# A change to a kernel

A Trainium2 kernel in raw Bass. Each change is traced through the code before it is run; then its result is given, and at the end why.

## The inputs

The reference program's inputs, by name, type and shape:

~~~text
x: float32 [8, 256, 512]
ctx_2048: float32 [8, 256, 512]
L0_xattn_ssm_kernel: float32 [32, 512]
L0_xattn_D: float32 [32]
L0_ffn_w1: float32 [2048, 512]
L0_ffn_b1: float32 [2048]
L0_ffn_w2: float32 [512, 2048]
L0_ffn_b2: float32 [512]
L1_xattn_context_lens: int32 [1]
L1_xattn_Wq: float32 [512, 512]
L1_xattn_bq: float32 [512]
L1_xattn_gq: float32 [512]
L1_xattn_Wk: float32 [512, 512]
L1_xattn_bk: float32 [512]
L1_xattn_gk: float32 [512]
L1_xattn_Wv: float32 [512, 512]
L1_xattn_bv: float32 [512]
L1_xattn_Wk_img: float32 [512, 512]
L1_xattn_bk_img: float32 [512]
L1_xattn_gk_img: float32 [512]
L1_xattn_Wv_img: float32 [512, 512]
L1_xattn_bv_img: float32 [512]
L1_xattn_Wo: float32 [512, 512]
L1_xattn_bo: float32 [512]
L1_ffn_wa: float32 [512, 16]
L1_ffn_rg: float32 [16, 512, 256]
L1_ffn_rgb: float32 [16, 256]
L1_ffn_rw1: float32 [16, 512, 256]
L1_ffn_rb1: float32 [16, 256]
L1_ffn_rw2: float32 [16, 256, 512]
L1_ffn_rb2: float32 [16, 512]
L1_ffn_sg: float32 [2, 512, 256]
L1_ffn_sgb: float32 [2, 256]
L1_ffn_sw1: float32 [2, 512, 256]
L1_ffn_sb1: float32 [2, 256]
L1_ffn_sw2: float32 [2, 256, 512]
L1_ffn_sb2: float32 [2, 512]
~~~

## The kernel

This version passes the check below. Parts that the changes do not touch are left out, as marked.

~~~python
from contextlib import ExitStack, contextmanager
import numpy as np
import concourse.bass as bass
from concourse import mybir
from concourse.alu_op_type import AluOpType as ALU
ACT = mybir.ActivationFunctionType
AX = mybir.AxisListType
F32 = mybir.dt.float32
BF16 = mybir.dt.bfloat16
I32 = mybir.dt.int32
U32 = mybir.dt.uint32
P = 128
B, S, D = 8, 256, 512
TOK = B * S
NT = TOK // P
DC = D // P
TPB = S // P
FF = 2048
# ... lines 19 to 27 left out
class Link:
    def __init__(self, engine, sem):
        self.engine, self.sem, self.start, self.n, self.i, self.per = engine, sem, 0, 0, None, 0
    def at(self):
        return self.start + self.n if self.i is None else self.i * self.per + (self.start + self.n)
    def __call__(self, instruction, wait=True):
        instruction.then_inc(self.sem, 1)
        self.n += 1
        if wait:
            self.engine.wait_ge(self.sem, self.at())
    @contextmanager
    def loop(self, count, per):
        self.start, self.n, self.per = self.start + self.n, 0, per
        with self.engine.Fori(0, count) as i:
            self.i = i
            yield i
        assert self.n == per, f"{self.n} steps in the loop's body"
        self.start, self.n, self.i = self.start + count * per, 0, None
def pair_at(i):
    return i * HD0 - i * (i - 1) // 2
class Kernel:
    def __init__(self, nc, ins, out, scratch, ctx):
        self.nc, self.ins, self.out, self.scratch = nc, ins, out, scratch
        sb = lambda name, shape, dt: ctx.enter_context(nc.sbuf_tensor(name, shape, dt))
        self.x = None
        self.ident = sb("ident", [P, P], F32)
        self.ident_b = sb("ident_b", [P, P], BF16)
        self.reverse = sb("reverse", [P, P], F32)
        self.ones = sb("ones", [P, P], F32)
        self.small = sb("small", [P, 8], F32)
        self.pow_half = sb("pow_half", [P, NT], F32)
        self.vectors = sb("vectors", [P, 24], F32)
        self.w1T = self.w2T = None
        self.open_semaphores, self.semaphores = ExitStack(), []
    def semaphore(self, name):
        self.semaphores.append(self.open_semaphores.enter_context(self.nc.semaphore(name)))
        return self.semaphores[-1]
# ... lines 65 to 70 left out
def stage_constants_and_ternary_weights(k):
    nc = k.nc
    W = FF * D // P
    HALF = 1024
    with ExitStack() as ctx:
        sb = lambda name, shape, dt: ctx.enter_context(nc.sbuf_tensor(name, shape, dt))
# ... lines 77 to 85 left out
        sem = k.semaphore
# ... lines 87 to 92 left out
        copied_even, dve_step = sem("w_copied_even"), sem("w_dve")
# ... lines 94 to 96 left out
        def group(wi, g):
            for j in range(HALF // P):
                col = g * HALF + j * P
# ... lines 100 to 137 left out
        def _(act):
            act.wait_ge(made, CONSTANTS)
            for wi in range(2):
                for h in range(2):
                    act.wait_ge(loaded[wi][h], 16)
                    half = slice(h * W // 2, (h + 1) * W // 2)
                    act.activation(tern[wi][:, half], raw[wi][:, half], ACT.Abs,
                                   accum_out=total[:, wi, h:h + 1]).then_inc(abs_summed, 1)
                act.wait_ge(inv_ready, wi + 1)
                act.activation(raw[wi][:, :], raw[wi][:, :], ACT.Identity, bias=k.small[:, 2:3],
                               scale=inv[:, wi:wi + 1]).then_inc(scaled, 1)
# ... lines 149 to 195 left out
def stage_transposes(k, ctxT, qT):
    nc = k.nc
    with ExitStack() as ctx:
        sb = lambda name, shape, dt: ctx.enter_context(nc.sbuf_tensor(name, shape, dt))
# ... lines 200 to 202 left out
        mean = sb("t_mean", [P, NT], F32)
        var = sb("t_var", [P, NT], F32)
        diff = sb("t_diff", [P, NT], F32)
        rstd = sb("t_rstd", [P, NT], F32)
        ps = [ctx.enter_context(nc.psum_tensor(f"ps_tr{i}", [P, D], F32)) for i in range(4)]
        sem = k.semaphore
        c_loaded = [sem(f"t_c{i}") for i in range(4)]
        c_used, transposed, evacuated = sem("t_cused"), sem("t_transposed"), sem("t_evac")
        var_ready, rstd_ready, xn_ready, dve_step = sem("t_var"), sem("t_rstd"), sem("t_xn"), sem("t_dve")
# ... lines 212 to 214 left out
        def _(sp):
            with sp.Fori(0, NT // 4) as i:
                for j in range(4):
                    sp.wait_ge(c_used, i * 4 + (j + 1))
                    sp.dma_start(c_in[j][:, :], c_dram[bass.ds(i * (4 * P) + j * P, P), :]).then_inc(c_loaded[j], 16)
# ... lines 220 to 239 left out
        def _(act):
            act.sem_inc(evacuated, 4)
            for n, dst in enumerate((ctxT, qT)):
                with act.Fori(0, NT // 4) as i:
                    for j in range(4):
                        act.wait_ge(transposed, i * 4 + (NT * n + j + 1))
                        act.activation(dst[:, :, bass.ds(i * (4 * P) + j * P, P)],
                                       ps[j][:, :].rearrange("p (c t) -> p c t", c=DC), ACT.Copy).then_inc(evacuated, 1)
        @block.vector
        def _(dve):
            link = Link(dve, dve_step)
            for t in range(NT):
                link(dve.bn_stats(stats[:, t, :], k.x[:, t, :]), wait=False)
            dve.wait_ge(dve_step, NT)
            mean_var(link, dve, stats, mean[:, :], var[:, :], diff[:, :], LN_EPS)
            dve.sem_inc(var_ready, 1)
            dve.wait_ge(rstd_ready, 1)
# ... lines 257 to 263 left out
        def _(pool):
            pool.wait_ge(var_ready, 1)
            pool.tensor_tensor(rstd[:, :], var[:, :], k.pow_half[:, :], ALU.pow).then_inc(rstd_ready, 1)
def stage_long_conv(k, ctxT, qT, outT):
    nc = k.nc
    BP = B * PAIRS
    with ExitStack() as ctx:
        sb = lambda name, shape, dt: ctx.enter_context(nc.sbuf_tensor(name, shape, dt))
# ... lines 272 to 275 left out
        sem = k.semaphore
# ... lines 277 to 292 left out
        def _(pool):
            with pool.Fori(0, H0 // 2) as i:
                for p in range(2):
                    pool.wait_ge(conv_done, i * 2 + (p + 1))
                    for c in range(HD0):
                        n = HD0 - c
                        at = i * (2 * HD0) + (p * HD0 + c)
# ... lines 300 to 318 left out
        def _(dve):
            dve.sem_inc(y_read, 2)
            with dve.Fori(0, H0 // 2) as i:
                for p in range(2):
                    dve.wait_ge(conv_done, i * 2 + (p + 3))
                    y = Y[p][:, :, 0:BP].rearrange("p c (b n) -> p c b n", b=B)
                    for c in range(HD0):
                        n = HD0 - c
                        at = i * (2 * HD0) + (p * HD0 + c)
                        dve.tensor_tensor(prod[p][:, :, :, c:, c], y[:, :, :, pair_at(c):pair_at(c) + n],
                                          q4[:, :, :, bass.ds(at, 1)].broadcast_to([P, DC, B, n]), ALU.mult)\
                           .then_inc(prod_ready, 1)
                        if n > 1:
                            last = dve.tensor_tensor(prod[p][:, :, :, c, c + 1:],
                                                     y[:, :, :, pair_at(c) + 1:pair_at(c) + n],
                                                     q4[:, :, :, bass.ds(at + 1, n - 1)], ALU.mult)
                            last.then_inc(prod_ready, 1)
                    per = 2 * HD0 - 1
                    dve.wait_ge(prod_ready, i * (2 * per) + (p + 1) * per)
                    dve.sem_inc(y_read, 1)
                    dve.tensor_reduce(o4[:, :, :, bass.ds(i * (2 * HD0) + p * HD0, HD0)], prod[p][:, :, :, :, :],
                                      AX.X, ALU.add).then_inc(reduced, 1)
def known(n):
    return isinstance(n, int)
def mean_var(link, dve, stats, mean, var, tmp, eps):
    link(dve.tensor_tensor(mean, stats[:, :, 1], stats[:, :, 4], ALU.add))
    link(dve.tensor_scalar(mean, mean, 0.5, None, ALU.mult))
    link(dve.tensor_tensor(tmp, stats[:, :, 1], stats[:, :, 4], ALU.subtract))
    link(dve.tensor_tensor(tmp, tmp, tmp, ALU.mult))
# ... lines 348 to 354 stand in the diff
        part = [sb(f"e_part{i}", [P, DC, P], F32) for i in range(4)]
        stats = sb("e_stats", [P, NT, 6], F32)
        hi, lo, var, tmp, r1 = (sb(f"e_{n}", [P, NT], F32) for n in ("hi", "lo", "var", "tmp", "r1"))
        ps = [ctx.enter_context(nc.psum_tensor(f"ps_e{i}", [P, D], F32)) for i in range(4)]
# ... lines 359 to 365 stand in the diff
            for dst, name, n in ((b1, "L0_ffn_b1", FF), (b2, "L0_ffn_b2", D)):
                sp.dma_start(dst[:, :], broadcast_rows(k.ins[name], n)).then_inc(b_loaded, 16)
            sp.wait_ge(b_loaded, 32)
        @block.scalar
        def _(act):
            with act.Fori(0, NT // 4) as i:
                for j in range(4):
                    act.wait_ge(transposed, i * 4 + (j + 1))
# ... lines 374 to 379 stand in the diff
        def _(pe):
            pe.sem_inc(transposed, 4)
            with pe.Fori(0, NT // 4) as i:
                for j in range(4):
                    pe.wait_ge(staged, i * 4 + (j + 1))
                    pe.wait_ge(added, i * 4 + (j + 1))
                    for c in range(DC):
                        last = pe.matmul(ps[j][:, c * P:(c + 1) * P], part[j][:, c, :], k.reverse[:, :], start=True, stop=True)
                    last.then_inc(transposed, 1)
        @block.vector
        def _(dve):
            link = Link(dve, dve_step)
            dve.sem_inc(added, 4)
            with dve.Fori(0, NT // 4) as i:
                for j in range(4):
                    t = bass.ds(i * 4 + j, 1)
                    dve.wait_ge(transposed, i * 4 + (j + 5))
                    dve.tensor_tensor(k.x[:, t, :], k.x[:, t, :], ps[j][:, :].unsqueeze(1), ALU.add).then_inc(added, 1)
                    dve.wait_ge(added, i * 4 + (j + 5))
                    dve.bn_stats(stats[:, t, :], k.x[:, t, :]).then_inc(seen, 1)
                    dve.tensor_reduce(hi[:, t], k.x[:, t, :], AX.X, ALU.max).then_inc(seen, 1)
                    dve.tensor_reduce(lo[:, t], k.x[:, t, :], AX.X, ALU.min).then_inc(seen, 1)
            dve.wait_ge(seen, 3 * NT)
            mean_var(link, dve, stats, mean[:, :], var[:, :], tmp[:, :], 0.0)
            link(dve.tensor_scalar(var[:, :], var[:, :], 1.0 + LN_EPS, LN_EPS * LN_EPS, ALU.mult, ALU.add))
            dve.sem_inc(var_ready, 1)
            link(dve.tensor_tensor(hi[:, :], hi[:, :], mean[:, :], ALU.subtract))
            link(dve.tensor_tensor(lo[:, :], mean[:, :], lo[:, :], ALU.subtract))
            link(dve.tensor_tensor(hi[:, :], hi[:, :], lo[:, :], ALU.max))
            dve.wait_ge(r_ready, 1)
            link(dve.tensor_tensor(hi[:, :], hi[:, :], r1[:, :], ALU.mult))
            link(dve.tensor_scalar(hi[:, :], hi[:, :], ACT_EPS, None, ALU.max))
            link(dve.reciprocal(tmp[:, :], hi[:, :]))
# ... lines 413 to 419 stand in the diff
        scaled = [sb(f"f_scaled{i}", [P, D], F32) for i in range(2)]
        qa = [sb(f"f_qa{i}", [P, D], BF16) for i in range(2)]
        qaT = [sb(f"f_qaT{i}", [P, DC, P], BF16) for i in range(2)]
        h = [sb(f"f_h{i}", [P, FF], F32) for i in range(2)]
# ... lines 424 to 474 stand in the diff
                link(dve.tensor_scalar(col(p, DEQUANT), col(p, AMAX), 1.0 / 127.0, k.small[:, 1:2], ALU.mult, ALU.mult), wait=False)
            def round_h(t, p):
                dve.wait_ge(h_scaled, t + 1)
                dve.tensor_scalar(qb[p][:, :], h[p][:, :], ROUND, None, ALU.subtract).then_inc(qb_ready, 1)
            def add_y(t, p):
                dve.wait_ge(y_psum, t + 1)
                dve.wait_ge(biased, t + 1)
# ... lines 482 to 519 stand in the diff
                    act.wait_ge(squared, t)
                act.activation(squares[:, :], h[p][:, :], ACT.Square, accum_out=col(p, SQUARE_SUM)).then_inc(squared, 1)
                act.wait_ge(squared, t + 1)
                act.activation(col(p, VAR), col(p, SQUARE_SUM), ACT.Identity, scale=1.0 / FF, bias=k.small[:, 3:4]).then_inc(var_ready, 1)
# ... lines 524 to 564 stand in the diff
            with pool.Fori(0, NT // 2 - 1) as i:
                for p in range(2):
                    step(i * 2 + p, p)
            for n in range(NT - 2, NT):
                step(n, n % 2)
        @block.tensor
        def _(pe):
            def transpose_qa(t, p):
                pe.wait_ge(qa_ready, t + 1)
                if not known(t) or t:
                    pe.wait_ge(qaT_ready, t)
# ... lines 576 to 589 stand in the diff
                for g in range(2):
                    if not known(t) or t:
                        pe.wait_ge(qbT_ready[g], t)
                    for c in range(8):
                        last = pe.transpose(psQ[g][:, c, :], qb[p][:, (8 * g + c) * P:(8 * g + c + 1) * P], k.ident_b[:, :])
                    last.then_inc(qbT_psum, 1)
            def down(t, p):
                if not known(t) or t:
                    pe.wait_ge(y_added, t)
                for c in range(FC):
                    if c % 8 == 0:
                        pe.wait_ge(qbT_ready[c // 8], t + 1)
                    last = pe.matmul(psY[:, :], qbT[p][:, c, :], k.w2T[:, c * D:(c + 1) * D],
# ... lines 603 to 625 stand in the diff
UNITS = HEADS // 2
VC = HD + 1
ROWS = {"bq": 0, "gq": 4, "bk": 8, "gk": 12, "sgb": 16, "sb1": 20}
SCORE_SCALE = float(HD) ** -0.5
def broadcast_rows(src, n):
    return bass.AP(tensor=src.tensor, offset=0, ap=[[0, P], [1, n]])
def three_products(pe, out, stationary, moving, first=True, last=True):
    for n, (a, b) in enumerate(((0, 0), (0, 1), (1, 0))):
        instruction = pe.matmul(out, stationary[a], moving[b], start=first and n == 0, stop=last and n == 2)
# ... lines 635 to 640 left out
def spread_on_diagonals(dve, k, diag, r):
    for t in range(TPB):
        last = dve.tensor_scalar(diag[:, t, :], k.ident[:, :], r[:, t:t + 1], None, ALU.mult)
# ... lines 644 to 646 left out
def stage_keys_values(k, ctxT, kw, vw, qw, ow, vectors, vbias, ks, v_hi, v_lo, x_mean, x_rstd, sel):
    nc = k.nc
    with ExitStack() as ctx:
        sb = lambda name, shape, dt: ctx.enter_context(nc.sbuf_tensor(name, shape, dt))
# ... lines 651 to 669 left out
        sem = lambda name: k.semaphore(("k_" + name))
        c_high, c_low, k_psum, v_psum, squared, sum_psum, var_ready, r_ready, diag_ready, r_psum = (
            sem(n) for n in ("ch", "cl", "kp", "vp", "sq", "sp", "vr", "rr", "di", "rp"))
        normed, k_high, k_low, v_full, v_high = (sem(n) for n in ("norm", "kh", "kl", "vf", "vh"))
        stacked, w_loaded = [sem("st0"), sem("st1")], [sem("wl0"), sem("wl1")]
        w_high, w_low, rows_zeroed, rows_loaded, rows_turned, vectors_ready, dve_step, b_loaded, stat_done, x_var_ready, sel_set = (
            sem(n) for n in ("wh", "wlo", "rz", "rl", "rt", "ve", "dve", "bl", "sd", "xv", "sel"))
        block = ctx.enter_context(nc.Block())
        at = lambda b: bass.ds(b * S, S)
# ... lines 679 to 682 left out
        def batches(engine, step, last=B - 1, beside=lambda b: None):
# ... lines 684 to 708 left out
            def step(b, p):
                pool.wait_ge(var_ready, b + 1)
                pool.tensor_tensor(r[:, :], v[:, :], k.pow_half[:, 0:TPB], ALU.pow).then_inc(r_ready, 1)
# ... lines 712 to 715 left out
        def _(sp):
            def step(b, p):
                sp.wait_ge(k_low, b + 1)
                for j, part in enumerate((k_hi[p], k_lo[p]) * 2):
                    rows = ks[bass.ds(b, 1), j * HD:(j + 1) * HD, :, :, :].rearrange("o d h c s -> (o h) d (c s)")
                    sp.dma_start(rows, part[:, :, :].rearrange("p c s -> p (c s)")).then_inc(stacked[p], 16)
# ... lines 722 to 732 left out
            sp.dma_start(vbias[:, :], broadcast_rows(k.ins["L1_xattn_bv_img"], D)).then_inc(b_loaded, 16)
# ... lines 734 to 742 left out
        def _(act):
            def split_context(b, p):
                act.activation(c_hi[p][:, :, :], ctxT[:, :, at(b)], ACT.Copy).then_inc(c_high, 1)
            def step(b, p):
                if exists(b):
                    squares(b, p)
                if exists(b - 1):
                    high(b - 1, 1 - p)
                if exists(b):
                    products(b, p)
            def squares(b, p):
# ... lines 754 to 758 left out
                for c in range(DC):
                    bias = vectors[:, ROWS["bk"] + c:ROWS["bk"] + c + 1]
                    act.activation(u[p][:, c, :], psK[c // 2][:, c % 2, :], ACT.Identity, bias=bias).then_inc(squared, 1)
                    act.activation(sq[:, c, :], psK[c // 2][:, c % 2, :], ACT.Square, bias=bias).then_inc(squared, 1)
            def products(b, p):
                for t in range(2):
                    act.wait_ge(v_full, b * 2 + (t + 1))
                    act.activation(vtile(v_hi, b, t), heads(vf[t][:, :]), ACT.Copy).then_inc(v_high, 1)
# ... lines 767 to 769 left out
            def high(b, p):
                act.wait_ge(normed, b * DC + DC)
                act.wait_ge(stacked[p], stack_count(b, p))
                act.activation(k_hi[p][:, :, :], kn[:, :, :], ACT.Copy).then_inc(k_high, 1)
            def split_weights(n):
                act.wait_ge(w_loaded[n % 2], 16 * (n // 2 + 1))
                act.activation(split[n][:, 0, :, :], raw[n % 2][:, :, :], ACT.Copy).then_inc(w_high, 1)
# ... lines 777 to 787 left out
            def step(b, p):
                if exists(b - 1):
                    normalise(b - 1, 1 - p)
                if exists(b):
                    products(b, p)
                    for t in range(TPB):
                        tile = bass.ds(b * TPB + t, 1)
                        dve.bn_stats(stats[:, tile, :], k.x[:, tile, :]).then_inc(stat_done, 1)
# ... lines 796 to 869 left out
            def step(b, p):
                if exists(b):
                    keys(b, p)
                if exists(b - 1):
                    spread(b - 1)
                if exists(b):
                    values(b, p, 0)
                    values(b, p, 1)
                    sums(b)
# ... lines 879 to 882 left out
def stage_attention(k, ks, v_hi, v_lo, qw, ow, vectors, x_mean, x_rstd, sel, stats):
    nc = k.nc
    with ExitStack() as ctx:
        sb = lambda name, shape, dt: ctx.enter_context(nc.sbuf_tensor(name, shape, dt))
# ... lines 887 to 909 left out
        sem = lambda name: k.semaphore(("at_" + name))
        b_loaded, dve_step, maxes_zeroed, stat_done = (sem(n) for n in ("bl", "dve", "mz", "sd"))
# ... lines 912 to 921 left out
        one = lambda a, t: a[:, bass.ds(t, 1)]
# ... lines 923 to 927 left out
        def steps(engine, step, link=None, per=0):
            for b in range(-2, 2):
                for u in range(UNITS):
                    step(b, b % 2, u)
            with (link.loop((B - 4) // 2, per) if link else engine.Fori(0, (B - 4) // 2)) as i:
                for p in range(2):
                    for u in range(UNITS):
                        step(i * 2 + (p + 2), p, u)
            for b in range(B - 2, B + 1):
                for u in range(UNITS):
                    step(b, b % 2, u)
# ... lines 939 to 941 left out
            def step(b, p, u):
                if u == 2 and in_q(b, 1):
                    if not known(b) or b >= 1:
                        sp.wait_ge(st_psum, b * G)
                    sp.dma_start(kb[1 - p][:, :, :, :], ks[bass.ds(b + 1, 1), :, :, :, :].rearrange("o p h c s -> (o p) h c s"))\
                      .then_inc(k_loaded[1 - p], 16)
                if u == 3 and in_q(b, 1):
                    for j, part in enumerate((q_hi, q_hi, q_lo, q_lo)):
                        if j % 2 == 0:
                            sp.wait_ge((q_high, q_low)[j // 2], b + 2)
                        for h in range(HC):
                            sp.dma_start(qs[1 - p][j * HD:(j + 1) * HD, h, :, :], part[h * HD:(h + 1) * HD, :, :])\
                              .then_inc(stacked[1 - p], 16)
# ... lines 955 to 960 left out
            def step(b, p, u):
                if u == 5 and in_q(b, 2):
                    for t in range(2):
                        pool.wait_ge(xn_ready, b * 2 + (4 + t + 1))
                        pool.tensor_tensor(xtile(b * 2 + (4 + t)), xtile(b * 2 + (4 + t)), bo[:, :].unsqueeze(1), ALU.add)\
                            .then_inc(biased, 1)
                if u == 0 and in_q(b, 1):
                    pool.wait_ge(var_ready, b + 2)
                    pool.tensor_tensor(r[:, :], v[:, :], k.pow_half[:, 0:TPB], ALU.pow).then_inc(r_ready, 1)
                if in_g(b, u, 0):
                    g = b * G + u
                    pool.wait_ge(p_high, g + 1)
                    pool.tensor_tensor(pl[u % 4][:, :, :, :], pf[u % 2][:, :, :, :], ph[u % 4][:, :, :, :], ALU.subtract)\
                        .then_inc(p_low, 1)
            steps(pool, step)
        @block.scalar
        def _(act):
            def biased_and_squared(q, c):
# ... lines 979 to 981 left out
                bias = vectors[:, ROWS["bq"] + c:ROWS["bq"] + c + 1]
# ... lines 983 to 1198 left out
FE = 256
# ... lines 1200 to 1209 left out
def stage_router(k, stats, xaff, sgu, sd, sel, gu_bias, down_bias, shared_bias):
    nc = k.nc
    with ExitStack() as ctx:
        sb = lambda name, shape, dt: ctx.enter_context(nc.sbuf_tensor(name, shape, dt))
        two = lambda name, shape, dt: [sb(f"{name}{i}", shape, dt) for i in range(2)]
        wa = sb("r_wa", [P, DC, E_N], F32)
        mean, var, tmp, rstd = (sb(f"r_{n}", [P, NT], F32) for n in ("mean", "var", "tmp", "rstd"))
# ... lines 1217 to 1222 left out
        bias = (gu_bias, down_bias, shared_bias)
# ... lines 1224 to 1226 left out
        w_loaded, w_high = [k.semaphore(f"r_w{i}") for i in range(6)], k.semaphore("r_whi")
# ... lines 1228 to 1230 left out
        sem = lambda name: k.semaphore(("r_" + name))
        wa_loaded, dve_step, var_ready, rstd_ready, xn_ready, added, x_psum, xT_ready, x_high, x_low, logits, exped = (
            sem(n) for n in ("wa", "dve", "var", "rstd", "xn", "add", "xp", "xT", "xh", "xl", "log", "ex"))
# ... lines 1234 to 1372 left out
def stage_route_and_shared(k, xaff, sgu, sd, shared_bias, W, expert, token, target, weight):
    nc = k.nc
    with ExitStack() as ctx:
        sb = lambda name, shape, dt: ctx.enter_context(nc.sbuf_tensor(name, shape, dt))
# ... lines 1377 to 1384 left out
        before = sb("s_before", [P, P], F32)
# ... lines 1386 to 1408 left out
        sem = lambda name: k.semaphore(("s_" + name))
        consts, both_ready, counted, dve_step, slots_ready, scattered = (sem(n) for n in ("co", "bo", "ct", "dve", "sl", "sc"))
        gu_psum, gelu_done, y_full, y_high, y_low, d_psum, d_added = (
# ... lines 1412 to 1575 left out
        def _(act):
# ... lines 1577 to 1584 left out
            for i in range(CH):
                for e in range(SH_N):
# ... lines 1587 to 1589 left out
                    for f in range(F2):
                        last = act.activation(gf[e][:, f, :], psG[e][:, f, :], ACT.Gelu,
                                              bias=k.vectors[:, ROWS["sgb"] + 2 * e + f:ROWS["sgb"] + 2 * e + f + 1])
# ... lines 1593 to 1602 left out
        def _(pe):
            def up(i, p, e):
                for ps, m in ((psG, 0), (psU, 1)):
                    for f in range(F2):
                        for c in range(DC):
                            col = c * FE + f * P
                            last = three_products(pe, ps[e][:, f, :], [sgu[:, s, e, m, col:col + P] for s in range(2)],
                                                  [xT[p][:, :, h, c * P:(c + 1) * P] for h in range(2)], c == 0, c == DC - 1)
                last.then_inc(gu_psum, 1)
# ... lines 1612 to 1624 left out
            def step(i, p):
                pe.wait_ge(xT_loaded[p], (i + 1 - p) * 8 + 8 if not known(i) else (i // 2 + 1) * 16)
                for e in range(SH_N):
                    pe.wait_ge(y_full, i * SH_N + (e - 1))
                    up(i, p, e)
                down(i - 1)
# ... lines 1631 to 1646 left out
def stage_experts(k, W, sel, gu_bias, down_bias, expert, token, target, weight):
    nc = k.nc
    with ExitStack() as ctx:
        sb = lambda name, shape, dt: ctx.enter_context(nc.sbuf_tensor(name, shape, dt))
# ... lines 1651 to 1659 left out
        psY = [ctx.enter_context(nc.psum_tensor(f"ps_ey{i}", [P, 2 * F2, P], F32)) for i in range(2)]
        psD = [ctx.enter_context(nc.psum_tensor(f"ps_ed{i}", [P, D], F32)) for i in range(2)]
        sem = lambda name: k.semaphore(("e_" + name))
        rows_loaded, raw_loaded, stored = ([sem(f"{n}{i}") for i in range(2)] for n in ("rl", "wl", "st"))
        x_psum, x_high, x_low, u_psum, gelu_done, y_full, yT_psum, y_high, y_low, d_psum, out_ready, w_high, w_low = (
# ... lines 1665 to 1669 left out
        def steps(engine, step):
            for n in range(-2, 3):
                step(n, n % 2)
            with engine.Fori(0, (NBLK - 5) // 2) as i:
                for p in range(2):
                    step(i * 2 + (p + 3), 1 - p)
            for n in range(3 + (NBLK - 5) // 2 * 2, NBLK + 3):
                step(n, n % 2)
# ... lines 1678 to 1691 left out
            def step(n, p):
                if exists(n + 2):
                    gather(n + 2, p)
                if exists(n - 2):
                    scatter(n - 2, p)
# ... lines 1697 to 1707 left out
            def step(n, p):
                if exists(n + 1):
                    load(n + 1, 1 - p)
            steps(sp, step)
        @block.scalar
        def _(act):
# ... lines 1714 to 1728 left out
            def gelu(j, p):
                act.wait_ge(u_psum, j + 1)
                if not first(j):
                    act.wait_ge(yT_psum, j - 1)
                act.activation(y[p][:, :], psU[p][:, 0:FE], ACT.Gelu).then_inc(gelu_done, 1)
# ... lines 1734 to 1738 left out
            def step(n, p):
                if exists(n - 1):
                    y_split(n - 1, 1 - p)
                if exists(n):
                    down_weights(n, p)
                if exists(n + 1):
                    x_split(n + 1, 1 - p)
                if exists(n):
                    gelu(n, p)
                if exists(n - 1):
                    out_rows(n - 1, 1 - p)
            steps(act, step)
        @block.vector
        def _(dve):
            def y_split(j, p):
                dve.wait_ge(y_high, j + 1)
                dve.tensor_tensor(y_lo[p][:, :, :], psY[p][:, 0:F2, :], y_hi[p][:, :, :], ALU.subtract).then_inc(y_low, 1)
            def down_weights(j, p):
                dve.wait_ge(w_high, j + 1)
                dve.tensor_tensor(w2[p][:, 1, :], raw[p][:, :], w2[p][:, 0, :], ALU.subtract).then_inc(w_low, 1)
# ... lines 1759 to 1763 left out
            def gate(j, p):
                dve.wait_ge(gelu_done, j + 1)
                dve.tensor_tensor(y[p][:, :], psU[p][:, FE:], y[p][:, :], ALU.mult).then_inc(y_full, 1)
            def step(n, p):
                if exists(n - 1):
                    y_split(n - 1, 1 - p)
                if exists(n):
                    down_weights(n, p)
                if exists(n + 1):
                    x_split(n + 1, 1 - p)
                if exists(n):
                    gate(n, p)
            steps(dve, step)
        @block.tensor
        def _(pe):
# ... lines 1779 to 1787 left out
            def up(j, p, e, halfway):
                pe.wait_ge(x_high, j + 1)
                pe.wait_ge(x_low, j + 1)
                if not first(j):
                    pe.wait_ge(y_full, j - 1)
                weights = lambda h, c: W[:, bass.ds(e, 1), h, c, :].rearrange("p o f -> p (o f)")
                pe.matmul(psU[p][:, :], sel[:, bass.ds(e, 1), :].rearrange("p o t -> p (o t)"), gu_bias[:, :], start=True, stop=False)
                for c in range(DC):
                    if c == DC // 2:
                        halfway()
                    last = three_products(pe, psU[p][:, :], [xT[p][:, h, c, :] for h in range(2)],
                                          [weights(h, c) for h in range(2)], False, c == DC - 1)
                last.then_inc(u_psum, 1)
# ... lines 1801 to 1817 left out
            def step(n, p):
                e, e_before = (pe.value_load(expert[0:1, bass.ds(j, 1)], min_val=0, max_val=E_N - 1) if exists(j) else None
                               for j in (n, n - 1))
                def halfway():
                    if exists(n - 1):
                        turn_y(n - 1, 1 - p)
                if exists(n):
                    up(n, p, e, halfway)
                else:
                    halfway()
                if exists(n + 1):
                    turn(n + 1, 1 - p)
                if exists(n - 1):
                    down(n - 1, 1 - p, e_before)
            steps(pe, step)
def stage_combine(k, out):
    nc = k.nc
    with ExitStack() as ctx:
        sb = lambda name, shape, dt: ctx.enter_context(nc.sbuf_tensor(name, shape, dt))
# ... lines 1837 to 1839 left out
        sem = lambda name: k.semaphore(("m_" + name))
# ... lines 1841 to 1856 left out
        def _(dve):
            for t in range(NT):
                b = t % SETS
                dve.wait_ge(loaded[b], 32 * (t // SETS + 1))
                dve.tensor_tensor(x[b][:, :], x[b][:, :], got[b][:, 0, :], ALU.add).then_inc(first_added, 1)
                dve.wait_ge(first_added, t + 1)
                dve.tensor_tensor(x[b][:, :], x[b][:, :], got[b][:, 1, :], ALU.add).then_inc(done, 1)
# ... lines 1864 to 1870 left out
def build(nc, ins, out, scratch):
    with ExitStack() as ctx:
        k = Kernel(nc, ins, out, scratch, ctx)
        left = lambda stack, name, shape, dt: stack.enter_context(nc.sbuf_tensor(name, shape, dt))
        residual = ExitStack()
        k.x = residual.enter_context(nc.sbuf_tensor("x_res", [P, NT, D], F32, side="right"))
        stats = left(ctx, "stats", [P, NT, 6], F32)
        with ExitStack() as attention:
            with ExitStack() as context:
                ctxT = context.enter_context(nc.sbuf_tensor("ctxT", [P, DC, TOK], F32, side="right"))
                with ExitStack() as low:
                    k.w1T = left(low, "w1T", [P, DC * FF], BF16)
                    k.w2T = left(low, "w2T", [P, FC * D], BF16)
                    stage_constants_and_ternary_weights(k)
                    mean, quant, dequant = (left(low, n, [P, NT], F32) for n in ("ffn_mean", "ffn_quant", "ffn_dequant"))
                    with ExitStack() as conv:
                        outT = left(conv, "outT", [P, DC, TOK], F32)
                        with ExitStack() as lower:
                            qT = left(lower, "qT", [P, DC, TOK], F32)
                            stage_transposes(k, ctxT, qT)
# ... lines 1891 to 1898 stand in the diff
                v_lo = left(attention, "v_lo", [P, NT, HEADS, VC], BF16)
                qw, ow = (left(attention, n, [P, 2, DC, D], BF16) for n in ("qw", "ow"))
                x_mean, x_rstd = (left(attention, n, [P, NT], F32) for n in ("x_mean", "x_rstd"))
                sel = left(attention, "sel", [P, 2, P], BF16)
                with ExitStack() as kv:
# ... lines 1904 to 1953 left out
~~~

## The check

Each version is built for the chip and then run in the instruction-level simulator with its race detector on. The run must end, and the outputs must be finite and agree with the reference within bounds. A version can fail by a data race, a semaphore race, a deadlock, NaN or inf, wrong values, a read of memory that it has not written, or a refusal by the build. The simulator fills memory that was never written with NaN and refuses most reads of bytes that still belong to an earlier tile.

## Change 1, to the kernel above

~~~diff
--- before.py
+++ after.py
@@ -348,7 +348,8 @@
     link(dve.tensor_tensor(var, stats[:, :, 2], stats[:, :, 5], ALU.add))
     link(dve.tensor_scalar(var, var, 1.0 / D, eps, ALU.mult, ALU.add))
     link(dve.scalar_tensor_tensor(var, tmp, 0.25, var, ALU.mult, ALU.add))
-def stage_ffn_entry(k, outT, mean, quant, dequant, b1, b2):
+BIAS_ROWS = 96
+def stage_ffn_entry(k, outT, mean, quant, dequant, b1, b1_parts, b2):
     nc = k.nc
     with ExitStack() as ctx:
         sb = lambda name, shape, dt: ctx.enter_context(nc.sbuf_tensor(name, shape, dt))
@@ -359,7 +360,7 @@
         sem = k.semaphore
         staged, transposed, added, seen, dve_step, var_ready, r_ready = (
             sem(f"e_{n}") for n in ("staged", "transposed", "added", "seen", "dve", "varr", "rr"))
-        b_loaded = k.semaphore("e_bload")
+        b_loaded, parts_made = k.semaphore("e_bload"), k.semaphore("e_parts")
         block = ctx.enter_context(nc.Block())
         @block.sync
         def _(sp):
@@ -374,6 +375,15 @@
                     act.activation(part[j][:, :, :], outT[:, :, bass.ds(i * (4 * P) + j * P, P)], ACT.Copy).then_inc(staged, 1)
         @block.gpsimd
         def _(pool):
+            parts = Link(pool, parts_made)
+            middle, low = slice(32, 64), slice(64, 96)
+            pool.wait_ge(b_loaded, 32)
+            parts(pool.tensor_copy(b1_parts[:, :], b1[:, :]))
+            parts(pool.tensor_tensor(b1[:, :], b1[:, :], b1_parts[:, :], ALU.subtract))
+            parts(pool.tensor_copy(b1_parts[middle, :], b1[middle, :]))
+            parts(pool.tensor_copy(b1_parts[low, :], b1[low, :]))
+            parts(pool.tensor_tensor(b1[low, :], b1[low, :], b1_parts[low, :], ALU.subtract))
+            parts(pool.tensor_copy(b1_parts[low, :], b1[low, :]))
             pool.wait_ge(var_ready, 1)
             pool.tensor_tensor(r1[:, :], var[:, :], k.pow_half[:, :], ALU.pow).then_inc(r_ready, 1)
         @block.tensor
@@ -413,7 +423,7 @@
             link(dve.tensor_tensor(tmp[:, :], tmp[:, :], r1[:, :], ALU.mult))
             link(dve.tensor_scalar(quant[:, :], tmp[:, :], 127.0, None, ALU.mult))
             link(dve.tensor_scalar(dequant[:, :], hi[:, :], 1.0 / 127.0, k.small[:, 0:1], ALU.mult, ALU.mult))
-def stage_ffn(k, mean, quant, dequant, b1, b2):
+def stage_ffn(k, mean, quant, dequant, b1_parts, b2):
     nc = k.nc
     with ExitStack() as ctx:
         sb = lambda name, shape, dt: ctx.enter_context(nc.sbuf_tensor(name, shape, dt))
@@ -424,51 +434,70 @@
         qb = [sb(f"f_qb{i}", [P, FF], BF16) for i in range(2)]
         qbT = [sb(f"f_qbT{i}", [P, FC, P], BF16) for i in range(2)]
         squares = sb("f_squares", [P, FF], BF16)
+        inverse = sb("f_inverse", [P, NT], F32)
+        inverse_parts = sb("f_inverse_parts", [P, NT, BIAS_ROWS], BF16)
+        inverse_rows = sb("f_inverse_rows", [P, NT, P], BF16)
         SUM, SQUARE_SUM, NEG_MEAN, VAR, RSTD, AMAX, INV, QUANT, DEQUANT = range(9)
         sc = [sb(f"f_sc{i}", [P, 9], F32) for i in range(2)]
         col = lambda p, c: sc[p][:, c:c + 1]
         psT = ctx.enter_context(nc.psum_tensor("ps_fT", [P, DC, P], BF16))
-        psH = [ctx.enter_context(nc.psum_tensor(f"ps_fH{i}", [P, 512], F32)) for i in range(DC)]
+        psH = ctx.enter_context(nc.psum_tensor("ps_fH", [P, DC, 512], F32))
         psQ = [ctx.enter_context(nc.psum_tensor(f"ps_fQ{i}", [P, 8, P], BF16)) for i in range(2)]
         psY = ctx.enter_context(nc.psum_tensor("ps_fY", [P, D], F32))
         sem = lambda name: k.semaphore(("f_" + name))
         dve_step, squared, var_ready = (sem(n) for n in ("dve", "sq", "var"))
-        qa_ready, qaT_psum, qaT_ready, h_psum, hb_ready, gelu_done = (
-            sem(n) for n in ("qa", "qaTp", "qaT", "hp", "hb", "gelu"))
-        mean_ready, rstd_ready, centred, quant_ready, h_scaled, qb_ready = (
-            sem(n) for n in ("mean", "rstd", "cent", "quant", "hsc", "qb"))
+        qa_ready, qaT_psum, qaT_ready, h_psum, gelu_done = (sem(n) for n in ("qa", "qaTp", "qaT", "hp", "gelu"))
+        rstd_ready, centred, quant_ready, h_scaled, qb_ready = (sem(n) for n in ("rstd", "cent", "quant", "hsc", "qb"))
         qbT_psum, y_psum, y_added, biased = (sem(n) for n in ("qbTp", "yp", "ya", "biased"))
+        parts_zeroed, parts_ready, parts_psum, rows_ready = (sem(n) for n in ("pz", "pr", "pp", "rr"))
         qbT_ready = [sem("qbT0"), sem("qbT1")]
         block = ctx.enter_context(nc.Block())
         tile = lambda t: k.x[:, bass.ds(t, 1), :]
         one = lambda a, t: a[:, bass.ds(t, 1)]
-        runs = lambda n, ahead: not known(n) or 0 <= n + ahead < NT
+        runs = lambda j: not known(j) or 0 <= j < NT
+        later = lambda j: not known(j) or j >= 2
+        def steps(engine, step, link=None, per=0):
+            turns = (NT - 6) // 2
+            for n in range(-3, 3):
+                step(n, n % 2)
+            with (link.loop(turns, per) if link else engine.Fori(0, turns)) as i:
+                for p in range(2):
+                    step(i * 2 + (p + 3), 1 - p)
+            for n in range(3 + 2 * turns, NT + 2):
+                step(n, n % 2)
         @block.vector
         def _(dve):
             link = Link(dve, dve_step)
             def quantise_x(t, p):
-                if not known(t) or t >= 2:
+                if later(t):
                     dve.wait_ge(qaT_psum, t - 1)
                 link(dve.tensor_scalar(scaled[p][:, :], tile(t), one(mean, t), one(quant, t), ALU.subtract, ALU.mult))
                 dve.tensor_scalar(qa[p][:, :], scaled[p][:, :], ROUND, ROUND, ALU.add, ALU.subtract).then_inc(qa_ready, 1)
-            def add_bias1(t, p):
-                dve.wait_ge(h_psum, t + 1)
-                if not known(t) or t >= 2:
-                    dve.wait_ge(qb_ready, t - 1)
-                for c in range(DC):
-                    dve.scalar_tensor_tensor(h[p][:, c * 512:(c + 1) * 512], psH[c][:, :], one(dequant, t),
-                                             b1[:, c * 512:(c + 1) * 512], ALU.mult, ALU.add).then_inc(hb_ready, 1)
-            def mean_of(t, p):
-                dve.wait_ge(gelu_done, t + 1)
-                dve.tensor_scalar(col(p, NEG_MEAN), col(p, SUM), -1.0 / FF, None, ALU.mult).then_inc(mean_ready, 1)
+            def split_inverse():
+                dve.wait_ge(parts_zeroed, 1)
+                part = lambda n: inverse_parts[:, :, n]
+                link(dve.reciprocal(inverse[:, :], dequant[:, :]))
+                link(dve.tensor_copy(part(0), inverse[:, :]))
+                link(dve.tensor_copy(part(32), inverse[:, :]), wait=False)
+                link(dve.tensor_copy(part(64), inverse[:, :]), wait=False)
+                link(dve.tensor_tensor(inverse[:, :], inverse[:, :], part(0), ALU.subtract))
+                link(dve.tensor_copy(part(1), inverse[:, :]))
+                link(dve.tensor_copy(part(33), inverse[:, :]), wait=False)
+                link(dve.tensor_tensor(inverse[:, :], inverse[:, :], part(1), ALU.subtract))
+                dve.tensor_copy(part(2), inverse[:, :]).then_inc(parts_ready, 1)
             def copy_qbT(t, p):
                 dve.wait_ge(qbT_psum, t * 2 + 2)
                 dve.tensor_copy(qbT[p][:, 8:, :], psQ[1][:, :, :]).then_inc(qbT_ready[1], 1)
+            def centre(t, p):
+                dve.wait_ge(gelu_done, t + 1)
+                link(dve.tensor_scalar(col(p, NEG_MEAN), col(p, SUM), -1.0 / FF, None, ALU.mult))
+                dve.tensor_scalar(h[p][:, :], h[p][:, :], col(p, NEG_MEAN), None, ALU.add).then_inc(centred, 1)
             def farthest(t, p):
                 dve.wait_ge(centred, t + 1)
-                link(dve.tensor_reduce(col(p, AMAX), h[p][:, :], AX.X, ALU.max, apply_absolute_value=True))
+                link(dve.tensor_reduce(col(p, AMAX), h[p][:, :], AX.X, ALU.max, apply_absolute_value=True), wait=False)
             def scale_of(t, p):
                 dve.wait_ge(rstd_ready, t + 1)
+                dve.wait_ge(dve_step, link.at())
                 link(dve.tensor_scalar(col(p, AMAX), col(p, AMAX), col(p, RSTD), ACT_EPS, ALU.mult, ALU.max))
                 link(dve.reciprocal(col(p, INV), col(p, AMAX)))
                 dve.tensor_scalar(col(p, QUANT), col(p, INV), 127.0, col(p, RSTD), ALU.mult, ALU.mult).then_inc(quant_ready, 1)
@@ -482,38 +511,37 @@
                 dve.scalar_tensor_tensor(tile(t), psY[:, :].unsqueeze(1), col(p, DEQUANT), tile(t), ALU.mult, ALU.add)\
                    .then_inc(y_added, 1)
             def step(n, p):
-                if runs(n, -2):
-                    copy_qbT(n - 2, p)
-                if runs(n, -1):
-                    farthest(n - 1, 1 - p)
-                    scale_of(n - 1, 1 - p)
-                if runs(n, 0):
-                    add_bias1(n, p)
-                if runs(n, -1):
-                    round_h(n - 1, 1 - p)
-                if runs(n, 2):
-                    quantise_x(n + 2, p)
-                if runs(n, 0):
-                    mean_of(n, p)
-                if runs(n, -2):
+                if runs(n):
+                    scale_of(n, p)
+                    round_h(n, p)
+                if runs(n - 1):
+                    copy_qbT(n - 1, 1 - p)
+                if runs(n + 1):
+                    centre(n + 1, 1 - p)
+                if runs(n + 3):
+                    quantise_x(n + 3, 1 - p)
+                if known(n) and n == -2:
+                    split_inverse()
+                if runs(n + 1):
+                    farthest(n + 1, 1 - p)
+                if runs(n - 2):
                     add_y(n - 2, p)
-            quantise_x(0, 0)
-            quantise_x(1, 1)
-            step(0, 0)
-            step(1, 1)
-            with link.loop((NT - 4) // 2, 10) as i:
-                for p in range(2):
-                    step(i * 2 + (p + 2), p)
-            for n in range(NT - 2, NT + 2):
-                step(n, n % 2)
+            steps(dve, step, link, 12)
         @block.scalar
         def _(act):
             def copy_qaT(t, p):
                 act.wait_ge(qaT_psum, t + 1)
                 act.activation(qaT[p][:, :, :], psT[:, :, :], ACT.Copy).then_inc(qaT_ready, 1)
+            def copy_inverse():
+                act.wait_ge(parts_psum, 1)
+                for g in range(2):
+                    act.activation(inverse_rows[0:BIAS_ROWS, 8 * g:8 * g + 8, :], psQ[g][0:BIAS_ROWS, :, :], ACT.Copy).then_inc(rows_ready, 1)
             def gelu(t, p):
-                act.wait_ge(hb_ready, t * 4 + 4)
-                act.activation(h[p][:, :], h[p][:, :], ACT.Gelu, accum_out=col(p, SUM)).then_inc(gelu_done, 1)
+                act.wait_ge(h_psum, t + 1)
+                if later(t):
+                    act.wait_ge(qb_ready, t - 1)
+                act.activation(h[p][:, :], psH[:, :, :].rearrange("p f n -> p (f n)"), ACT.Gelu, scale=one(dequant, t),
+                               accum_out=col(p, SUM)).then_inc(gelu_done, 1)
             def square(t, p):
                 act.wait_ge(centred, t + 1)
                 if not known(t) or t:
@@ -524,41 +552,34 @@
             def copy_qbT(t, p):
                 act.wait_ge(qbT_psum, t * 2 + 1)
                 act.activation(qbT[p][:, 0:8, :], psQ[0][:, :, :], ACT.Copy).then_inc(qbT_ready[0], 1)
-            def centre(t, p):
-                act.wait_ge(mean_ready, t + 1)
-                act.activation(h[p][:, :], h[p][:, :], ACT.Identity, bias=col(p, NEG_MEAN)).then_inc(centred, 1)
             def scale(t, p):
                 act.wait_ge(quant_ready, t + 1)
                 act.activation(h[p][:, :], h[p][:, :], ACT.Identity, bias=k.small[:, 2:3],
                                scale=col(p, QUANT)).then_inc(h_scaled, 1)
             def step(n, p):
-                if runs(n, 1):
-                    copy_qaT(n + 1, 1 - p)
-                if runs(n, -2):
-                    copy_qbT(n - 2, p)
-                if runs(n, -1):
-                    scale(n - 1, 1 - p)
-                if runs(n, 0):
-                    gelu(n, p)
-                    centre(n, p)
-                    square(n, p)
-            copy_qaT(0, 0)
-            step(0, 0)
-            step(1, 1)
-            with act.Fori(0, (NT - 4) // 2) as i:
-                for p in range(2):
-                    step(i * 2 + (p + 2), p)
-            for n in range(NT - 2, NT + 2):
-                step(n, n % 2)
+                if runs(n):
+                    scale(n, p)
+                if runs(n + 1):
+                    gelu(n + 1, 1 - p)
+                if runs(n - 1):
+                    copy_qbT(n - 1, 1 - p)
+                if runs(n + 2):
+                    copy_qaT(n + 2, p)
+                if known(n) and n == -2:
+                    copy_inverse()
+                if runs(n + 1):
+                    square(n + 1, 1 - p)
+            steps(act, step)
         @block.gpsimd
         def _(pool):
+            pool.memset(inverse_parts[:, :, :], 0.0).then_inc(parts_zeroed, 1)
             def add_bias2(t, p):
                 pool.wait_ge(qa_ready, t + 1)
                 pool.tensor_tensor(tile(t), tile(t), b2[:, :].unsqueeze(1), ALU.add).then_inc(biased, 1)
             def step(n, p):
                 pool.wait_ge(var_ready, n + 1)
                 pool.tensor_tensor(col(p, RSTD), col(p, VAR), k.pow_half[:, 0:1], ALU.pow).then_inc(rstd_ready, 1)
-                if runs(n, 2):
+                if runs(n + 2):
                     add_bias2(n + 2, p)
             add_bias2(0, 0)
             add_bias2(1, 1)
@@ -576,14 +597,24 @@
                 for c in range(DC):
                     last = pe.transpose(psT[:, c, :], qa[p][:, c * P:(c + 1) * P], k.ident_b[:, :])
                 last.then_inc(qaT_psum, 1)
+            def turn_inverse():
+                pe.wait_ge(parts_ready, 1)
+                for t in range(NT):
+                    last = pe.transpose(psQ[t // 8][0:BIAS_ROWS, t % 8, :], inverse_parts[:, t, :], k.ident_b[:, :])
+                last.then_inc(parts_psum, 1)
             def up(t, p):
                 pe.wait_ge(qaT_ready, t + 1)
                 if not known(t) or t:
-                    pe.wait_ge(hb_ready, t * 4)
+                    pe.wait_ge(gelu_done, t)
                 for f in range(DC):
                     for c in range(DC):
-                        last = pe.matmul(psH[f][:, :], qaT[p][:, c, :], k.w1T[:, c * FF + f * 512:c * FF + (f + 1) * 512],
-                                         start=(c == 0), stop=(c == DC - 1))
+                        pe.matmul(psH[:, f, :], qaT[p][:, c, :], k.w1T[:, c * FF + f * 512:c * FF + (f + 1) * 512],
+                                  start=(c == 0), stop=False)
+                if known(t) and t == 0:
+                    pe.wait_ge(rows_ready, 2)
+                for f in range(DC):
+                    last = pe.matmul(psH[:, f, :], inverse_rows[0:BIAS_ROWS, bass.ds(t, 1), :].rearrange("p o t -> p (o t)"),
+                                     b1_parts[0:BIAS_ROWS, f * 512:(f + 1) * 512], start=False, stop=True)
                 last.then_inc(h_psum, 1)
             def transpose_qb(t, p):
                 pe.wait_ge(qb_ready, t + 1)
@@ -603,23 +634,17 @@
                                      start=(c == 0), stop=(c == FC - 1))
                 last.then_inc(y_psum, 1)
             def step(n, p):
-                if runs(n, 1):
-                    transpose_qa(n + 1, 1 - p)
-                if runs(n, -2):
+                if runs(n + 1):
+                    up(n + 1, 1 - p)
+                if runs(n - 1):
+                    transpose_qb(n - 1, 1 - p)
+                if runs(n + 2):
+                    transpose_qa(n + 2, p)
+                if known(n) and n == -2:
+                    turn_inverse()
+                if runs(n - 2):
                     down(n - 2, p)
-                if runs(n, -1):
-                    transpose_qb(n - 1, 1 - p)
-                if runs(n, 1):
-                    up(n + 1, 1 - p)
-            transpose_qa(0, 0)
-            up(0, 0)
-            step(0, 0)
-            step(1, 1)
-            with pe.Fori(0, (NT - 4) // 2) as i:
-                for p in range(2):
-                    step(i * 2 + (p + 2), p)
-            for n in range(NT - 2, NT + 2):
-                step(n, n % 2)
+            steps(pe, step)
 RMS_EPS = 1e-6
 HEADS, HD = 16, 32
 HC = P // HD
@@ -1891,8 +1916,9 @@
                             stage_long_conv(k, ctxT, qT, outT)
                         b1, b2 = (low.enter_context(nc.sbuf_tensor(n, [P, w], F32, side="right"))
                                   for n, w in (("ffn_b1", FF), ("ffn_b2", D)))
-                        stage_ffn_entry(k, outT, mean, quant, dequant, b1, b2)
-                    stage_ffn(k, mean, quant, dequant, b1, b2)
+                        b1_parts = low.enter_context(nc.sbuf_tensor("ffn_b1_parts", [P, FF], BF16, side="right"))
+                        stage_ffn_entry(k, outT, mean, quant, dequant, b1, b1_parts, b2)
+                    stage_ffn(k, mean, quant, dequant, b1_parts, b2)
                 k.retire_semaphores()
                 ks = scratch["keys"]
                 v_hi = left(attention, "v_hi", [P, NT, HEADS, VC], BF16)
~~~

### Trace

1. Diff in order:
- `stage_ffn_entry` gains `b1_parts`; `BIAS_ROWS = 96`.
- Semaphore `e_parts` is added.
- GpSimd builds three bf16 parts of `b1` before its `pow`.
- `stage_ffn` takes `b1_parts`. It adds `inverse`, `inverse_parts` and `inverse_rows`. `psH` becomes one [P, 4, 512] tensor. `hb`/`mean` semaphores go; `pz`, `pr`, `pp`, `rr` come. `steps` is new.
- Vector: `add_bias1` and `mean_of` go; `split_inverse` and `centre` come; `farthest` loses its wait and `scale_of` gains one; the step order changes and `per` becomes 12.
- Scalar: `copy_inverse` is added, Gelu reads PSUM with a scale, and its step is reordered.
- GpSimd: one memset, and new `runs` arguments.
- Tensor: `turn_inverse`, a bias matmul in `up`, a new step order.
- `build` allocates `ffn_b1_parts` (4 KiB).

2. Are the bias parts right? `b_loaded` reaches 32 before the first copy. `b1_parts` takes bf16(b1) on all rows, and `b1` then holds the residual. Rows 32..63 take the middle part; rows 64..95 take it, subtract it and then hold the low part. `Link` waits after every instruction, and each GpSimd core stays within its own partitions. All operands are in SBUF. The rows hold high, middle and low, as intended.

3. Is every byte of the bias operands written? GpSimd zeroes `inverse_parts`, and `split_inverse` waits `parts_zeroed` 1. It fills columns 0, 32, 64 with the high part, 1 and 33 with the middle, 2 with the low. The two copies with `wait=False` stand before the subtract that overwrites `inverse` in program order. Each subtract waits at `link.at()`, so `parts_ready` follows all six columns. The products are hi·hi, mid·hi, lo·hi, hi·mid, mid·mid, hi·lo, giving b1/dequant closely. `dequant` is positive, since `hi` was clamped at `ACT_EPS`.

4. Do `turn_inverse` and `up` respect PSUM? Sixteen [96, 128] bf16 outputs go to `psQ[0]` and `psQ[1]`, eight each. `copy_inverse` waits `parts_psum` 1 and writes rows 0..95, exactly what the matmul reads. `up(0)` waits `rows_ready` 2, and `transpose_qb(0)`, which reuses `psQ`, comes two steps later on PE. `psH[:, f, :]` is one 2 KiB bank per f; each bank's group starts at c == 0 and ends with the bias matmul, so no `first_mm` falls inside another group of that bank. Banks: psT 1, psH 4, psQ 2, psY 1, eight in all. Gelu across four banks is allowed, as the skill says a single instruction may read several.

5. The `steps` ranges: turns = (16 − 6)/2 = 5. Static n is −3..2, the loop covers 3..12, and the tail 13..17. Inside, n+3 peaks at 15 and n−2 begins at 1. Parity 1−p for n = 2i+p+3 is n's parity. Links per step: `scale_of` 3 (AMAX, INV, DEQUANT), `centre` 1, `quantise_x` 1, `farthest` 1, which is 6; two steps make 12, matching `per`.

6. Can the new order deadlock? First trips: DVE at −3 quantises tile 0, and at −2 tile 1 followed by the inverse. PE at −2 transposes tile 0, then turns the inverse; ACT at −2 copies both. At −1, `up(0)` → `gelu(0)` → `centre(0)` → `square(0)`, while DVE runs `farthest(0)`. Step 0: GpSimd supplies rstd 0, `scale_of(0)` → `scale(0)` → `round_h(0)`. Middle, n = 5: `up(6)` needs gelu 5 (ACT step 4); `transpose_qb(4)` needs `round_h(4)` (DVE step 4); `down(3)` needs `qbT_ready` 4 (step 4) and `y_added` 3 (`add_y(2)`, step 4). Last, n = 17: only `down(15)` and `add_y(15)` run. Each wait points to an earlier step or an earlier position, so no cycle appears.

7. Reuse of the double buffers. `gelu(t)` overwrites `h[p]` after `qb_ready` t−1, hence after `round_h(t-2)`. `up(t)` waits `gelu_done` t for `psH`. `round_h(n)` overwrites `qb[p]` after DVE's earlier `copy_qbT(n-2)` waited on `transpose_qb(n-2)`. `qbT[1-p]` at step n was last used by `down(n-3)`, which `add_y(n-3)` awaited at DVE step n−1. ACT is behind that too through `quant_ready`; at n = 16, PE order with `qbT_psum` covers it. These hold.

8. Columns of `sc`, two sets by parity. AMAX: `farthest(n+1)` writes set 1−p, and `scale_of(n+1)` first waits `link.at()`, closing the lost wait. SUM, NEG_MEAN, VAR, RSTD and QUANT are consumed before the second following tile. What of DEQUANT? `scale_of(n, p)` ends with `col(p, DEQUANT)` from the tile-n AMAX, while `add_y(n - 2, p)` multiplies `psY` by `col(p, DEQUANT)`. Both run at step n, `scale_of` first, in the same parity.

9. Run step 8 with numbers. n = 0: DEQUANT of set 0 receives tile 0. n = 1: set 1 receives tile 1. n = 2: `scale_of(2, 0)` overwrites set 0 with tile 2, then `add_y(0, 0)` reads set 0 for tile 0. n = 7: `scale_of(7, 1)` overwrites before `add_y(5, 1)`. n = 15: tile 15 replaces 13 before `add_y(13, 1)`. At n = 16 and 17 `runs(n)` is false, so tiles 14 and 15 are right. Tiles 0..13 use another token's scale. In the old order `scale_of(n - 1, 1 - p)` wrote the other set at step n, so tile n−2 kept its value.

10. Could that surface as a race instead? Writer and reader are both on VectorE. The DEQUANT link has `wait=False`, but `centre` or `quantise_x` waits `link.at()` before `add_y` in steps 2..12. At n = 13, 14 `centre` still waits, while n = 15 has neither `centre(16)` nor `quantise_x(18)`. There, `round_h(15)` waits `h_scaled` 16, which follows `quant_ready`, not DEQUANT; but `add_y(13)` follows waits and two intervening VectorE instructions, `round_h` and `copy_qbT`. Does a semaphore order DEQUANT before it? `round_h(15)` increments `qb_ready` after DEQUANT in FIFO order; PE awaits it in `transpose_qb(15)`, and DVE's `copy_qbT(15)` waits on that only at step 16. At step 15 `down(13)` comes after `transpose_qb(14)`, which needs only `qb_ready` 15. The dependency on DEQUANT 15 therefore rests on engine order alone. A detector might report this single tail access.

11. Weighing: the stale-set fault is certain on every schedule and touches 14 of 16 tiles with finite scales from the wrong tokens, typically off by several percent or more. The tail ordering in step 10 is weaker and could turn the report into a data race. Space growth is about 11 KiB beside large transient buffers, with no sign of overflow. The forecast is finite but wrong FFN outputs.

Verdict before the run: it gives wrong values (chance of passing: 4 in 100).

### Result

The version failed with a data race.

~~~text
RaceCondition: Single-core race (core 0)
READ(f_sc1) without proper synchronization with prior op WRITE(f_sc1) which is DVE instruction #846, but this READ is only synchronized with DVE instructions through #845.
Prior Instruction I-1673 : DVE TensorScalarPtr out=[dt.float32@f_sc1_set+8:[[9, 128], [1, 1]]] in=[dt.float32@f_sc1_set+5:[[9, 128], [1, 1]], 0.007874015748031496, dt.float32@small_set+1:[[8, 128], [1, 1]]] op0=AluOpType.mult reverse0=False op1=AluOpType.mult reverse1=False apply_transpose=False is_tensor_scalar_addr=False is_scalar_tensor_tensor=False is_tensor_tensor_scan=False negate_second_output=False  update:S[f_dve]++1
Current Instruction I-1680 : DVE TensorScalarPtr wait:S[f_biased]>=14 out=[dt.float32@x_res_set+6656:[[8192, 128], [1, 512]]] in=[dt.float32@ps_fY_set:[[512, 128], [1, 512]], dt.float32@f_sc1_set+8:[[9, 128], [1, 1]], dt.float32@x_res_set+6656:[[8192, 128], [1, 512]]] op0=AluOpType.mult reverse0=False op1=AluOpType.add reverse1=False apply_transpose=False is_tensor_scalar_addr=False is_scalar_tensor_tensor=True is_tensor_tensor_scan=False negate_second_output=False  update:S[f_ya]++1
~~~

## Trying a fix

Steps 8 to 10 found this: `scale_of(15)` writes `f_sc1_set+8` (#846, I-1673) before `add_y(13)` reads it (I-1680, `f_biased` 14, `x_res` 6656), synchronized only through #845. The repair must preserve each tile's DEQUANT for two steps; per-tile columns do so without reordering engines.

~~~diff
--- before.py
+++ after.py
@@ -436,4 +436,5 @@
         squares = sb("f_squares", [P, FF], BF16)
         inverse = sb("f_inverse", [P, NT], F32)
+        y_scale = sb("f_y_scale", [P, NT], F32)
         inverse_parts = sb("f_inverse_parts", [P, NT, BIAS_ROWS], BF16)
         inverse_rows = sb("f_inverse_rows", [P, NT, P], BF16)
@@ -502,5 +503,5 @@
                 link(dve.reciprocal(col(p, INV), col(p, AMAX)))
                 dve.tensor_scalar(col(p, QUANT), col(p, INV), 127.0, col(p, RSTD), ALU.mult, ALU.mult).then_inc(quant_ready, 1)
-                link(dve.tensor_scalar(col(p, DEQUANT), col(p, AMAX), 1.0 / 127.0, k.small[:, 1:2], ALU.mult, ALU.mult), wait=False)
+                link(dve.tensor_scalar(one(y_scale, t), col(p, AMAX), 1.0 / 127.0, k.small[:, 1:2], ALU.mult, ALU.mult), wait=False)
             def round_h(t, p):
                 dve.wait_ge(h_scaled, t + 1)
@@ -509,5 +510,5 @@
                 dve.wait_ge(y_psum, t + 1)
                 dve.wait_ge(biased, t + 1)
-                dve.scalar_tensor_tensor(tile(t), psY[:, :].unsqueeze(1), col(p, DEQUANT), tile(t), ALU.mult, ALU.add)\
+                dve.scalar_tensor_tensor(tile(t), psY[:, :].unsqueeze(1), one(y_scale, t), tile(t), ALU.mult, ALU.add)\
                    .then_inc(y_added, 1)
             def step(n, p):
~~~

Each tile now keeps its own scale, so `add_y(13)` no longer meets tile 15's write. Tiles 0 to 14 are covered by the next `scale_of` wait; tile 15 by `round_h(15)`, `transpose_qb(15)` and `copy_qbT(15)`. The link count stays 12, and the tensor costs 64 bytes per partition. The remaining risk is a hidden fault in the last steps or the numerical bounds after the new bias products; neither looks likely. Chance of passing: 88 in 100.

The patched version passed the check.

The run confirms that the version with per-tile columns passes; it was not run on a chip. The patch cures the fault: tile t's scale stays in its own column of `y_scale` until `add_y(t)` reads it. It gives up 64 bytes per partition and no overlap that the change introduced. `DEQUANT` and column 8 of `sc` are now unused. No other printed scalar shows the same slip.

## Why change 1 failed

The deciding rule is that a VectorE read of bytes which an earlier VectorE instruction wrote needs a semaphore wait that covers the write, or an explicit drain between the two; engine order does not count. The Trainium skill's VectorE page says that the pipeline drain alone does not make a read after a write on one engine safe. Before the change, `scale_of(n - 1, 1 - p)` wrote the other set in step n, so tile n−2's scale survived until its read and later waits had already covered it.

A chip would be harmed by the overwrite. The missing wait alone probably would not hurt: that page measured that one intervening DVE op removes the stale read, and `round_h` and `copy_qbT` intervene here.

The trace in hindsight. Steps 8 to 10 found the overwrite and the exact uncovered pair; step 11 ranked them wrongly. It called the tail ordering "weaker" and the value fault "certain on every schedule". Both are fixed by the printed instruction order: step 15 always issues the write and then the read with no covering wait. The check's values are compared only after a run has ended, while the race detector is on during it, so the access in step 15 is met first. Step 10 had already noted that the dependency "rests on engine order alone", and "might report" left that unresolved although the code's own link waits treat a same-engine dependency as needing a semaphore.

Step 11's "several percent or more" had no basis; the size of the value error was not shown by a run. Its space figure holds: 4096 + 64 + 3072 + 4096 = 11328 bytes. Step 2's clause that each GpSimd core stays within its own partitions is false for the slices that start at partition 32 or 64, because the cores are counted from the operand's start partition; its conclusion stands, since `Link` waits after every instruction. Step 3 counts two copies with `wait=False`; there are three, `part(32)` and `part(64)` before the first subtract and `part(33)` before the second. The wrong tile's scale is absent from the patched version.

To carry over. When a software pipeline is reordered, check for every per-tile scalar that its double-buffer set is not rewritten before the last read, and in the last trips check which guarded-off step had supplied the wait for a `wait=False` write. An uncovered access in the tail is met before any comparison of final values.
